# A change to a kernel

A Trainium2 kernel in raw Bass. Each change is traced through the code before it is run; then its result is given, and at the end why.

## The inputs

From the reference program:

~~~python
kernel_name = 'mk_decoder_preln_d4_seqx_r8_040d6f'
~~~

The reference program's inputs, by name, type and shape:

~~~text
x: float32 [8, 128, 128]
ctx_1024: float32 [8, 128, 128]
mask_BxS2_bf1: bool [8, 128]
L0_attn_ln_w: float32 [128]
L0_attn_ln_b: float32 [128]
L0_attn_W_in: float32 [128, 512]
L0_attn_conv_w: float32 [256, 1, 4]
L0_attn_conv_b: float32 [256]
L0_attn_W_xproj: float32 [256, 136]
L0_attn_W_dt: float32 [8, 256]
L0_attn_b_dt: float32 [256]
L0_attn_A_log: float32 [256, 64]
L0_attn_D: float32 [256]
L0_attn_W_out: float32 [256, 128]
L0_xattn_W_q: float32 [128, 128]
L0_xattn_W_kv: float32 [128, 256]
L0_xattn_W_c: float32 [128, 128]
L0_ffn_gate_weight: float32 [8, 128]
L0_ffn_w_gate: float32 [8, 64, 128]
L0_ffn_w_up: float32 [8, 64, 128]
L0_ffn_w_down: float32 [8, 128, 64]
L0_ffn_ws_gate: float32 [128, 128]
L0_ffn_ws_up: float32 [128, 128]
L0_ffn_ws_down: float32 [128, 128]
L1_attn_qkv_w: float32 [384, 128]
L1_attn_qkv_b: float32 [384]
L1_attn_proj_w: float32 [128, 128]
L1_attn_proj_b: float32 [128]
L1_attn_rel_pos_emb: float32 [255, 128]
L1_xattn_W: float32 [128, 256]
L1_xattn_b: float32 [128]
L1_ffn_Wg: float32 [128, 16]
L1_ffn_bg: float32 [16]
L1_ffn_bias: float32 [16]
L1_ffn_W1: float32 [16, 128, 256]
L1_ffn_b1: float32 [16, 256]
L1_ffn_W2: float32 [16, 256, 128]
L1_ffn_b2: float32 [16, 128]
L2_attn_wq: float32 [128, 128]
L2_attn_wk: float32 [128, 32]
L2_attn_wv: float32 [128, 32]
L2_attn_wo: float32 [128, 128]
L2_xattn_w_sim: float32 [384]
L2_xattn_b_sim: float32 [1]
L2_xattn_W_qv: float32 [512, 128]
L2_xattn_b_qv: float32 [128]
L2_ffn_ln1_w: float32 [128]
L2_ffn_ln1_b: float32 [128]
L2_ffn_ln2_w: float32 [128]
L2_ffn_ln2_b: float32 [128]
L2_ffn_Wqkv: float32 [128, 384]
L2_ffn_bqkv: float32 [384]
L2_ffn_Wo: float32 [128, 128]
L2_ffn_bo: float32 [128]
L2_ffn_gate_W: float32 [128, 8]
L2_ffn_fc1_w: float32 [8, 512, 128]
L2_ffn_fc1_b: float32 [8, 512]
L2_ffn_fc2_w: float32 [8, 128, 512]
L2_ffn_fc2_b: float32 [8, 128]
L3_attn_W_attn: float32 [128, 256]
L3_attn_b_attn: float32 [256]
L3_attn_W_k2: float32 [128, 128]
L3_attn_b_k2: float32 [128]
L3_attn_W_proj: float32 [128, 128]
L3_attn_b_proj: float32 [128]
L3_xattn_Wq: float32 [128, 128]
L3_xattn_bq: float32 [128]
L3_xattn_Wk: float32 [128, 128]
L3_xattn_bk: float32 [128]
L3_xattn_Wv: float32 [128, 128]
L3_xattn_bv: float32 [128]
L3_xattn_Wo: float32 [128, 128]
L3_xattn_bo: float32 [128]
L3_ffn_shared_up: float32 [512, 128]
L3_ffn_shared_gate: float32 [512, 128]
L3_ffn_shared_down: float32 [128, 512]
L3_ffn_routed_up: float32 [7, 512, 128]
L3_ffn_routed_gate: float32 [7, 512, 128]
L3_ffn_routed_down: float32 [7, 128, 512]
L3_ffn_router_w: float32 [7, 128]
~~~

## The kernel

This version passes the check below. Parts that the changes do not touch are left out, as marked.

~~~python
from contextlib import ExitStack
import numpy as np
import concourse.bass as bass
from concourse import mybir
F32 = mybir.dt.float32
BF16 = mybir.dt.bfloat16
U8 = mybir.dt.uint8
U32 = mybir.dt.uint32
I32 = mybir.dt.int32
ACT = mybir.ActivationFunctionType
ALU = mybir.AluOpType
AX = mybir.AxisListType
B, S, D = 8, 128, 128
T = B * S
# ... lines 15 to 25 left out
ROW = D + 2
BLOCKS = {"L1f": 31, "L2f": 23, "L3f": 22}
class Steps:
    def __init__(self, sem):
        self.sem, self.n, self.i, self.k = sem, 0, None, 0
# ... lines 31 to 37 left out
    def done(self, engine, instruction):
        engine.wait_ge(self.sem, self.inc(instruction))
# ... lines 40 to 47 left out
        self.sem, self.n, self.base = sem, 0, 0
    def by(self, n):
        self.n += n
        return n
    def at(self, n):
        return self.base + n
class Ring:
    def __init__(self, sem, depth, spare=0):
        self.sem, self.depth, self.spare = sem, depth, spare
# ... lines 57 to 62 left out
    table, at = {}, 0
# ... lines 64 to 67 left out
MAMBA = [("ident", 128), ("ln_w", 1), ("ln_b", 1), ("W_in", 2 * INNER), ("conv_w", IC * TAPS), ("conv_b", IC),
         ("W_xproj", IC * (RANK + 4 * STATE)), ("W_dt", INNER), ("b_dt", IC), ("A_log", IC * STATE), ("Dskip", IC),
         ("W_out", IC * D), ("pair_rows", 2 * QUADS), ("order", 128), ("alternate", 128)]
# ... lines 71 to 93 left out
class Model:
# ... lines 95 to 99 left out
        def sem(name):
            return ctx.enter_context(nc.semaphore(name))
# ... lines 102 to 151 left out
        self.sb, self.sem = sb, sem
        self.tallies = {}
    def tally(self, name):
        if name not in self.tallies:
            self.tallies[name] = Tally(self.sem(f"moe_{name}"))
        self.tallies[name].base = self.tallies[name].n
        return self.tallies[name]
# ... lines 159 to 167 left out
        at, n = ROWS_AT[name]
# ... lines 169 to 214 left out
class Norm:
# ... lines 216 to 224 left out
    def emit(self, block, complete=None):
# ... lines 226 to 228 left out
        def copy_turned(engine, half):
            out, in_ = m.XNT[:, half * HALF:(half + 1) * HALF], ps[:, half * HALF:(half + 1) * HALF]
            if engine is nc.vector:
# ... lines 232 to 280 left out
            copy_turned(nc.scalar, 1)
def project(nc, m, jobs):
    with ExitStack() as ctx:
        ps = [ctx.enter_context(nc.psum_tensor(f"proj_ps{m.n_proj}_{i}", [128, HALF], F32)) for i in range(4)]
        block = ctx.enter_context(nc.Block())
        base_p, base_e = m.n_proj, m.n_evac
        units = [(j, half) for j in range(len(jobs)) for half in range(T // HALF)]
        m.n_proj += len(units)
        m.n_evac += len(units)
        cols = lambda half: slice(half * HALF, (half + 1) * HALF)
        @block.tensor
        def _(pe):
            for u, (j, half) in enumerate(units):
                weights, sources = jobs[j][1:3]
                if u >= 4:
                    pe.wait_ge(m.evac, base_e + u - 3)
                for i, (w, s) in enumerate(zip(weights, sources)):
                    t = nc.tensor.matmul(ps[u % 4][0:w.shape[1], :], w, s[:, cols(half)], start=(i == 0),
                                         stop=(i == len(weights) - 1))
                t.then_inc(m.proj, 1)
        @block.scalar
        def _(act):
            for u, (j, half) in enumerate(units):
                out, weights, sources, bias, func = (*jobs[j], None)[:5]
                act.wait_ge(m.proj, base_p + u + 1)
                in_ = ps[u % 4][0:weights[0].shape[1], :]
                out = out(half) if callable(out) else out[:, cols(half)]
                if len(out.shape) == 3:
                    in_ = in_.rearrange("p (b s) -> p b s", b=out.shape[1])
                if bias is None:
                    c = nc.scalar.activation(out, in_, func or ACT.Copy)
                else:
                    c = nc.scalar.activation(out, in_, func or ACT.Identity, bias=bias)
                c.then_inc(m.evac, 1)
class Inputs:
    def __init__(self, nc, m, parts, v_source=None, v_weight=None, v_bias=None, turn=None, fresh=False):
# ... lines 317 to 330 stand in the diff
        if self.turn:
            self.swapped = [[sb(f"swapped{j}{half}", [128, B // 2, S]) for half in range(2)] for j in range(2)]
    @staticmethod
    def flat(bank):
        return bank.rearrange("p a b -> p (a b)")
    def at(self, j, half):
        return self.order.index((j, half)) + 1
    def out(self, j, half):
        return self.parts[j][0][:, half * HALF:(half + 1) * HALF]
    def product(self, pe, j, half):
        out, source, *weights = self.parts[j]
        source = source[:, half * HALF:(half + 1) * HALF]
        if self.turn:
            if half:
                pe.wait_ge(self.taken.sem, self.taken.at(self.at(j, 0)))
            for bank, weight in zip(self.pair[j], weights):
                t = self.nc.tensor.matmul(self.flat(bank), weight, source, start=True, stop=True)
        else:
            t = self.nc.tensor.matmul(self.flat(self.bank[j, half]), weights[0], source, start=True, stop=True)
        t.then_inc(self.made.sem, self.made.by(1))
    def values(self, half):
        for b in range(4 * half, 4 * half + 4):
            t = self.nc.tensor.matmul(self.value_bank[half][:, b % 4, :], self.v_source[:, b * S:(b + 1) * S],
                                      self.v_weight, start=True, stop=True)
        t.then_inc(self.values_made.sem, self.values_made.by(1))
    def take(self, dve, j, half):
        out = self.out(j, half).rearrange("p (b s) -> p b s", b=B // 2)
        dve.wait_ge(self.made.sem, self.made.at(self.at(j, half)))
        self.nc.vector.tensor_tensor(out, self.pair[j][0], self.turn[0](half), ALU.mult)
        self.nc.vector.tensor_tensor(self.swapped[j][half][:], self.pair[j][1], self.turn[1](half), ALU.mult
                                     ).then_inc(self.taken.sem, self.taken.by(1))
    def add(self, pool, j, half):
        out = self.out(j, half).rearrange("p (b s) -> p b s", b=B // 2)
# ... lines 364 to 369 stand in the diff
                                  ).then_inc(self.ready.sem, self.ready.by(1))
    def copy_values(self, engine, half):
        m = self.m
        engine.wait_ge(self.values_made.sem, self.values_made.at(half + 1))
        out = m.V[:, 4 * half:4 * half + 4, :, 0:DH]
        in_ = self.value_bank[half].rearrange("p b (h d) -> p b h d", h=H)
        if self.v_bias is not None:
            bias = self.v_bias.rearrange("p (h d) -> p h d", h=H).unsqueeze(1).to_broadcast([S, B // 2, H, DH])
            t = self.nc.vector.tensor_tensor(out, in_, bias, ALU.add)
        else:
            t = self.nc.scalar.activation(out, in_, ACT.Copy)
        t.then_inc(self.values_ready.sem, self.values_ready.by(1))
    def copy_rows(self):
        m = self.m
        self.nc.vector.tensor_copy(m.V[:, :, :, 0:DH], m.XN[:].rearrange("p b (h d) -> p b h d", h=H)
                                   ).then_inc(self.values_ready.sem, self.values_ready.by(2))
    def set_spare(self):
        m = self.m
# ... lines 388 to 394 stand in the diff
            pe.wait_ge(self.spare_set.sem, self.spare_set.at(2))
class Output:
    def __init__(self, nc, m, weight, bias_row=None, bias_times=1.0, target=None, norm=None):
        self.nc, self.m, self.weight, self.bias_row, self.bias_times = nc, m, weight, bias_row, bias_times
        self.Y = m.X if target is None else target
        self.norm = norm or (m.X, m.XN)
    def enter(self, call, ctx, sb, scores, PT):
        m = self.m
        self.OT = sb("OT", [D, T])
        self.turned_bank, self.sum_bank = scores[0:2], scores[2:4]
        self.turned, self.copied, self.projected = m.tally("o_turned"), m.tally("o_copied"), m.tally("o_projected")
        self.stage = Norm(self.nc, m, ctx, *self.norm, ps=PT[:].rearrange("p k j s -> p (k j s)"))
    def turn(self, b):
        t = self.nc.tensor.transpose(self.turned_bank[b // 4][:, b % 4, :], self.m.O[:, b, :], self.m.w("ident"))
        if b in (3, 6, 7):
            t.then_inc(self.turned.sem, self.turned.by(1))
    def copy(self, act, k):
        first, last = ((0, 4), (4, 7), (7, 8))[k]
        act.wait_ge(self.turned.sem, self.turned.at(k + 1))
        in_ = self.turned_bank[first // 4][:, first % 4:first % 4 + last - first, :]
        out = self.OT[:, first * S:last * S].rearrange("p (b s) -> p b s", s=S)
        self.nc.scalar.activation(out, in_, ACT.Copy).then_inc(self.copied.sem, self.copied.by(1))
    def project(self, b):
        t = self.nc.tensor.matmul(self.sum_bank[b // 4][:, b % 4, :], self.OT[:, b * S:(b + 1) * S], self.weight,
                                  start=True, stop=True)
        if b % 4 == 3:
            t.then_inc(self.projected.sem, self.projected.by(1))
    def wait_copied(self, pe, k):
        pe.wait_ge(self.copied.sem, self.copied.at(k + 1))
    def add_bias(self):
        self.m.dve_steps.inc(self.nc.vector.scalar_tensor_tensor(
            out=self.Y[:], in0=bcast_mid(self.bias_row, B), scalar=self.bias_times, in1=self.Y[:], op0=ALU.mult,
            op1=ALU.add))
    def add(self, dve, half):
        dve.wait_ge(self.projected.sem, self.projected.at(half + 1))
        if half == 0:
            dve.wait_ge(self.m.dve_steps.sem, self.m.dve_steps.n)
        bs = slice(4 * half, 4 * half + 4)
        return self.m.dve_steps.sem, self.m.dve_steps.inc(
            self.nc.vector.tensor_tensor(self.Y[:, bs, :], self.Y[:, bs, :], self.sum_bank[half], ALU.add))
def attend(nc, m, QT, KT, O, bias, beside=None, inputs=None, output=None, mixed=None):
    call = m.n_attn
    m.n_attn += 1
    U0, B0 = call * B * NG, call * B
    UNITS = B * NG
    with ExitStack() as ctx:
        sb = lambda name, shape, dt=F32: ctx.enter_context(nc.sbuf_tensor(f"{name}_a{call}", shape, dt))
        ps = lambda name, shape: ctx.enter_context(nc.psum_tensor(f"{name}{call}", shape, F32))
        KH = [sb(f"KH{i}", [D, HG, S]) for i in range(2)]
        shifted = [sb(f"shifted{i}", [S, HG, S]) for i in range(4)]
        PTs = [sb(f"PTs{i}", [S, HG, S]) for i in range(4)]
        POs = [sb(f"POs{i}", [128, NG, S]) for i in range(2)]
        nmax, rsum = sb("nmax", [S, 4, HG]), sb("rsum", [S, 2, H])
        score_banks = [ps(f"scores{i}_", [S, HG, S]) for i in range(4)]
        scores = [bank[:] for bank in score_banks]
        PTw = ps("PT", [S, 2, HG, S])
        PT = [PTw[:, i, :, :] for i in range(2)]
        PO_bank, back_bank = ps("PO", [128, NG, S]), ps("back", [S, NG, 128])
        PO, back = PO_bank[:], back_bank[:]
        if inputs is not None:
            inputs.enter(call, sb, scores, PT, PO, back)
        if output is not None:
            output.enter(call, ctx, sb, scores, PTw)
        block = ctx.enter_context(nc.Block())
        ident = m.w("ident")
        turned = inputs is not None and inputs.turn
        @block.gpsimd
        def _(pool):
            def mask_keys(b):
                if beside is not None and b >= 2:
                    beside(pool, b - 2)
                if b >= 2:
                    pool.wait_ge(m.scored, U0 + (b - 1) * NG)
                if inputs is not None and b % 4 == 0:
                    inputs.wait_ready(pool, 1, b // 4)
# ... lines 470 to 476 stand in the diff
                inputs.set_spare()
            mask_keys(1)
            if turned:
                inputs.add(pool, 0, 1)
                inputs.add(pool, 1, 1)
            for b in range(2, B):
                mask_keys(b)
        @block.tensor
        def _(pe):
            def add_bias(u):
                if u >= 4:
                    pe.wait_ge(m.exped, U0 + u - 3)
                elif u >= 2 and inputs is not None:
                    if inputs.v_source is not None:
                        pe.wait_ge(inputs.values_ready.sem, inputs.values_ready.at(u - 1))
                    else:
                        inputs.wait_ready(pe, 2, u - 2)
                for k, (w, x) in enumerate(bias(u % NG, u // NG)):
                    nc.tensor.matmul(scores[u % 4], w, x, start=(k == 0), stop=False)
            def score(u):
                g, b = u % NG, u // NG
                rows = slice(32 * g, 32 * g + 32)
                if g == 0:
                    pe.wait_ge(m.kh_ready, B0 + b + 1)
                    if inputs is not None and b % 4 == 0:
                        inputs.wait_ready(pe, 0, b // 4)
                nc.tensor.matmul(scores[u % 4], QT[rows, b * S:(b + 1) * S], KH[b % 2][rows, :, :], start=False,
                                 stop=True).then_inc(m.scored, 1)
            def turn(u):
                pe.wait_ge(m.exped, U0 + u + 1)
                if u >= 2:
                    pe.wait_ge(m.pt_copied, U0 + u - 1)
                elif turned:
                    pe.wait_ge(inputs.taken.sem, inputs.taken.at(inputs.at(0, 1)))
                for j in range(HG):
                    t = nc.tensor.transpose(PT[u % 2][:, j, :], shifted[u % 4][:, j, :], ident)
                t.then_inc(m.p_turned, 1)
            def weigh(u):
# ... lines 515 to 518 left out
                if g == 0 and inputs is not None:
                    if b == 0 and turned:
                        pe.wait_ge(inputs.taken.sem, inputs.taken.at(inputs.at(1, 1)))
# ... lines 522 to 538 left out
            if inputs is not None:
                for j, half in inputs.early:
# ... lines 541 to 556 left out
            for u in range(0, UNITS, 2):
                turn(u)
                turn(u + 1)
# ... lines 560 to 572 left out
            if output is not None:
                pe.wait_ge(m.out_done, B0 + 4)
                for b in range(4):
                    output.turn(b)
            weigh(UNITS - 2)
            weigh(UNITS - 1)
            if output is not None:
# ... lines 580 to 582 left out
                pe.wait_ge(m.out_done, B0 + 7)
                for b in range(4, 7):
                    output.turn(b)
            turn_back(B - 1)
            if output is not None:
                output.wait_copied(pe, 1)
                for b in range(4, 7):
                    output.project(b)
                pe.wait_ge(m.out_done, B0 + 8)
                output.turn(7)
                output.wait_copied(pe, 2)
                output.project(7)
        @block.vector
        def _(dve):
            def highest(u):
                if u >= 4:
                    dve.wait_ge(m.exped, U0 + u - 3)
                dve.wait_ge(m.scored, U0 + u + 1)
                nc.vector.tensor_reduce(nmax[:, u % 4, :], scores[u % 4], AX.X, ALU.min).then_inc(m.maxed, 1)
            def copy(u):
                dve.wait_ge(m.p_turned, U0 + u + 1)
                if u >= 4:
                    dve.wait_ge(m.weighed, U0 + u - 3)
                nc.vector.tensor_copy(PTs[u % 4][:], PT[u % 2]).then_inc(m.pt_copied, 1)
            def normalise(b):
                dve.wait_ge(m.turned_back, B0 + b + 1)
                po = back.rearrange("p g (j e) -> p (g j) e", j=HG)
                m.dve_steps.done(dve, nc.vector.reciprocal(rsum[:, b % 2, :], po[:, :, DH]))
                t = nc.vector.tensor_tensor(O[:, b, :].rearrange("p (h d) -> p h d", h=H), po[:, :, 0:DH],
                                            bcast_last(rsum[:, b % 2, :], DH), ALU.mult)
                if mixed is not None:
                    m.dve_steps.done(dve, t)
                    P, weight = mixed
                    t = nc.vector.scalar_tensor_tensor(out=P[:, b, :], in0=O[:, b, :], scalar=weight, in1=P[:, b, :],
                                                       op0=ALU.mult, op1=ALU.add)
                t.then_inc(m.out_done, 1)
# ... lines 619 to 626 stand in the diff
                    inputs.copy_values(dve, half)
            for u in range(4):
                highest(u)
            for u in range(0, UNITS, 2):
                copy(u)
                copy(u + 1)
                if u == 0 and turned:
                    inputs.take(dve, 1, 1)
                if u == 4 and output is not None and output.bias_row is not None:
                    output.add_bias()
                for k in (u + 4, u + 5):
                    if k < UNITS:
                        highest(k)
                if u % NG == 2 and u > NG:
                    normalise(u // NG - 1)
            normalise(B - 1)
        @block.scalar
        def _(act):
            def exp(u):
                if u >= 4:
                    act.wait_ge(m.p_turned, U0 + u - 3)
                act.wait_ge(m.maxed, U0 + u + 1)
                for j in range(HG):
                    t = nc.scalar.activation(shifted[u % 4][:, j, :], scores[u % 4][:, j, :], ACT.Exp, scale=-1.0,
                                             bias=nmax[:, u % 4, j:j + 1])
                t.then_inc(m.exped, 1)
            def evacuate(b):
                act.wait_ge(m.weighed, U0 + (b + 1) * NG)
                if b >= 2:
                    act.wait_ge(m.turned_back, B0 + b - 1)
                nc.scalar.activation(POs[b % 2][:], PO, ACT.Copy).then_inc(m.po_copied, 1)
            m.load_table(act, ACT.Exp)
            if inputs is not None and not turned:
                for j, half in inputs.early:
                    inputs.shift(act, j, half)
            if inputs is not None and inputs.v_source is not None and inputs.v_bias is None:
# ... lines 663 to 686 left out
        py = ctx.enter_context(nc.psum_tensor(f"tail_y{n}", [S, B, D], F32))
# ... lines 688 to 715 left out
        def add(dve, half):
            dve.wait_ge(m.proj, base_p + 3 + half)
            bs = slice(4 * half, 4 * half + 4)
            return m.dve_steps.sem, m.dve_steps.inc(
                nc.vector.tensor_tensor(Y[:, bs, :], Y[:, bs, :], py[:, bs, :], ALU.add))
# ... lines 721 to 723 left out
        py = ctx.enter_context(nc.psum_tensor(f"sum_y{m.n_proj}", [S, B, D], F32))
# ... lines 725 to 739 left out
        def add(dve, half):
            dve.wait_ge(m.proj, base + half + 1)
            bs = slice(4 * half, 4 * half + 4)
            return m.dve_steps.sem, m.dve_steps.inc(
                nc.vector.tensor_tensor(m.X[:, bs, :], m.X[:, bs, :], py[:, bs, :], ALU.add))
# ... lines 745 to 779 left out
def mamba_inputs(nc, m, u, gate, delta, du, A, A_pairs, D_order, B2, C2, Cz, du_stored, spread):
    with ExitStack() as ctx:
# ... lines 782 to 932 left out
        def _(pool):
# ... lines 934 to 942 left out
            for c in range(IC):
                nc.gpsimd.tensor_tensor(A_pairs[:, c, :, :, :].rearrange("p i j n -> p (i j) n"),
                                        bcast_mid(A[:, c, :], 2 * QUADS), bcast_last(m.w("pair_rows"), STATE), ALU.mult)
                nc.gpsimd.tensor_scalar(D_order[:, c, :], m.w("order"), m.w("Dskip")[:, c:c + 1], None, ALU.mult)
def scan_block(nc, m, u, gate, delta, du, A_pairs, D_order, B2, C2, Cz, du_stored, spread):
# ... lines 948 to 950 left out
    with ExitStack() as ctx:
# ... lines 952 to 959 left out
        py = decay[2][:].rearrange("p s i t -> p (s i) t")
# ... lines 961 to 974 left out
        gated, widened, loaded_first = m.sem("mamba_gated"), m.sem("mask_widened"), m.sem("loaded_first")
# ... lines 976 to 1017 left out
        def _(pe):
# ... lines 1019 to 1036 left out
            def gather(n, part):
                b = n // IC
                if part == 0:
# ... lines 1040 to 1043 left out
                for turn in range(TURNS[part], TURNS[part + 1]):
                    half = turn // 16
                    for i in range(4):
                        token = 64 * half + 16 * i + turn % 16
                        t = nc.tensor.matmul(Y[32 * i:32 * i + 32, n % 2, half, :], Cz[:, token, :],
                                             at_token[n % 2][:, :, token], start=(turn % 16 == 0), stop=(turn % 16 == 15))
                if part == 2:
# ... lines 1051 to 1076 left out
            for p in range(TILES // 2 + 5):
# ... lines 1078 to 1086 left out
                if p == TILES // 2 + 3:
                    pe.wait_ge(gated, 2)
# ... lines 1089 to 1091 left out
                if p == TILES // 2 + 4:
                    pe.wait_ge(gated, 4)
# ... lines 1094 to 1106 left out
            pe.wait_ge(gated, 5)
# ... lines 1108 to 1151 left out
        def gate_at(dve, c, first, end):
            at = slice(first * S, end * S)
            dve.wait_ge(y_copied, IC * (end - 1) + c + 1)
            nc.vector.tensor_tensor(du[:, c, at], du[:, c, at], gate[:, c, at], ALU.mult).then_inc(gated, 1)
        def add(dve, half):
            if half == 1:
                gate_at(dve, IC - 1, B - 1, B)
            dve.wait_ge(m.proj, base + half + 1)
            bs = slice(4 * half, 4 * half + 4)
            return m.dve_steps.sem, m.dve_steps.inc(
                nc.vector.tensor_tensor(m.X[:, bs, :], m.X[:, bs, :], py[:, bs, :], ALU.add))
# ... lines 1163 to 1187 left out
class Route:
    def __init__(self, nc, m, ctx, E, weight, kind, comb, rows=(), onehot=None, ps=None):
# ... lines 1190 to 1196 left out
        self.best, self.index = sb("best", [S, B, 8]), sb("index", [S, B, 8], U32)
        self.indexf, self.wt, self.tmp = sb("indexf", [S, B, 2]), sb("wt", [S, B, 2]), sb("tmp", [S, B])
        self.ps = ps if ps is not None else ctx.enter_context(nc.psum_tensor(f"logits{n}", [S, B, EP], F32))
    def emit(self, block):
        nc, m, n, E, EP, kind, comb = self.nc, self.m, self.n, self.E, self.EP, self.kind, self.comb
        val, eq, best, index, indexf = self.val, self.eq, self.best, self.index, self.indexf
# ... lines 1203 to 1205 left out
        def _(dve):
# ... lines 1207 to 1231 left out
            for b in range(B):
                k = steps.inc(nc.vector.max_index(index[:, b, :], best[:, b, :], val[:, b, :]))
            dve.wait_ge(steps.sem, k)
            steps.done(dve, nc.vector.tensor_copy(indexf[:], index[:, :, 0:2]))
# ... lines 1236 to 1281 left out
def sparse_stage(nc, m, layer, routed, FC, kind, func, weights, source, rows=(), b2=None, gated=False, last=False,
                 residual=None, affine=None):
    E, EP = routed, 16 if routed > 8 else 8
# ... lines 1285 to 1289 left out
    down = 2 * F if gated else F
    WIDTH = down + F + (0 if gated else FC)
    UPS, HIDS, LAG = (2, 3, 1) if gated else (3, 4, 2)
    TURNS = 2 if gated else 1
    XTS = 3
    BESIDE = 2 * FC if gated else 0
    N = EP * 16
    slots = m.dram[f"slots_{layer}"]
    results = m.dram["results"][0:2 * T + NB * 128, :]
    with ExitStack() as ctx:
        sb = lambda name, shape, dt=F32: ctx.enter_context(nc.sbuf_tensor(f"{name}_s{call}", shape, dt))
        bank = lambda name: ctx.enter_context(nc.psum_tensor(f"{name}_s{call}", [128, HALF], F32))
        sem = lambda name: m.tally(name)
        onehot = sb("onehot", [S, EP, 16], BF16)
        seen, place, count = sb("seen", [S, N]), sb("place", [S, EP, 16]), sb("count", [S, EP, 16])
        blocks, ends, first = sb("blocks", [S, EP]), sb("ends", [S, EP]), sb("first", [S, EP])
        slot, slot_i = sb("slot", [S, 16]), sb("slot_i", [S, 16], I32)
        past, expert, expert_i = sb("past", [1, NB, EP]), sb("expert", [1, NB]), sb("expert_i", [1, NB], I32)
        dead = [m.mamba_pack[:, 128:], m.small_pack[:, SMALL_AT["L0x_q"][0]:SMALL_AT[f"{layer}_router"][0]]]
        W = [space[:, i * WIDTH:(i + 1) * WIDTH] for space in dead for i in range(space.shape[1] // WIDTH)]
        W += [sb(f"W{i}", [128, WIDTH])[:] for i in range(2)]
        DEEP = len(W)
        hid = [sb(f"hid{i}", [128, FC, 128]) for i in range(HIDS)]
        rows_out = sb("rows_out", [S, 2, B, ROW])
        xs, XT = sb("xs", [128, NB, ROW]), [sb(f"XT{i}", [D, HALF]) for i in range(XTS)]
        back = sb("back", [S, 2, B, D])
        G = [bank(f"G{i}") for i in range(UPS)]
        turned_ps = [bank(f"turned{i}") for i in range(TURNS)]
        Y = [bank(f"Y{i}") for i in range(2)]
        if gated:
            U = [bank(f"U{i}") for i in range(2)]
            silu = [sb(f"silu{i}", [128, HALF]) for i in range(2)]
            shared = sb("shared", [128, WIDTH])
            shared_hid = [m.pos_bias[:].rearrange("p (c x) s -> p c (x s)", c=FC), sb("shared_hid", [128, FC, HALF])[:]]
            shared_loaded, shared_down = sem("shared_loaded"), sem("shared_down")
        else:
            comb, part, combT = sb("comb", [S, B, EP]), sb("part", [S, B, EP]), sb("combT", [EP, T])
            comb_ready, comb_turned, comb_copied, b2_done = (
                sem(n) for n in ("comb_ready", "comb_turned", "comb_copied", "b2_done"))
        begun = sem("begun")
# ... lines 1330 to 1336 stand in the diff
        turned, turned_copied, up_done, acted, hid_ready = (
            sem(n) for n in ("turned", "turned_copied", "up_done", "acted", "hid_ready"))
        downed, y_weighed, returned = (sem(n) for n in ("downed", "y_weighed", "returned"))
        brought = [sem(f"brought{half}_") for half in range(2)]
        combined = sem("combined")
        hidden = hid_ready if gated else acted
        steps = m.dve_steps
        rank = turned_ps[0]
        four = lambda t: t[:].rearrange("p (j d) -> p j d", j=4)
        halves = [slice(0, B // 2), slice(B // 2, B)]
        cols = lambda half: slice(half * HALF, (half + 1) * HALF)
        block = ctx.enter_context(nc.Block())
        if residual is not None:
            residual_added = sem("residual_added")
            @block.gpsimd
            def _(pool):
                nc.gpsimd.tensor_tensor(m.X[:], m.X[:], residual[:], ALU.add).then_inc(residual_added.sem, residual_added.by(1))
        route.emit(block)
        @block.sync
        def _(sp):
            def fetch(j):
                e = sp.value_load(expert_i[0:1, j:j + 1], min_val=0, max_val=E - 1)
                if j >= DEEP:
                    sp.wait_ge(downed.sem, downed.at(j - DEEP + 1))
                sp.dma_start(W[j % DEEP], weights[bass.ds(e, 1)].squeeze(0)).then_inc(w_loaded[j % DEEP].sem, w_loaded[j % DEEP].by(16))
            if gated:
                sp.dma_start(shared[:], weights[E]).then_inc(shared_loaded.sem, shared_loaded.by(16))
# ... lines 1364 to 1370 stand in the diff
            for j in range(DEEP, NB):
                fetch(j)
            sp.wait_ge(returned.sem, returned.at(16 * NB))
            for half in range(2):
                for k in range(2):
                    rows = m.dram["results"][k * T + half * HALF:k * T + (half + 1) * HALF, :]
                    sp.dma_start(back[:, k, halves[half], :], rows.rearrange("(b t) d -> t b d", t=S)
                                 ).then_inc(brought[half].sem, brought[half].by(16))
            if last:
                for half in range(2):
                    sp.wait_ge(combined.sem, combined.at(half + 1))
                    sp.dma_start(m.dram["out"][:, halves[half], :], m.X[:, halves[half], :]).then_inc(m.stored, 16)
        @block.gpsimd
        def _(pool):
            nc.gpsimd.tensor_copy(rows_out[:, :, :, D].bitcast(I32), m.w("numbers").rearrange("p (k b) -> p k b", k=2)
                                  ).then_inc(numbered.sem, numbered.by(1))
            pool.wait_ge(m.slots_set, 48)
            pool.wait_ge(numbered.sem, numbered.at(1))
            pool.wait_ge(copied_out.sem, copied_out.at(2))
            pool.wait_ge(weight_set.sem, weight_set.at(1))
            pool.wait_ge(placed.sem, placed.at(1))
# ... lines 1392 to 1399 stand in the diff
                nc.gpsimd.indirect_dma_start(results, bass.IndirectOffsetOnAxis(ap=number, axis=0), xs[:, j, 0:D], None
                                             ).then_inc(returned.sem, returned.by(16))
        @block.tensor
        def _(pe):
            def turn(q):
                pe.wait_ge(slots_loaded[q].sem, slots_loaded[q].at(16))
                if q >= TURNS:
                    pe.wait_ge(turned_copied.sem, turned_copied.at(q - TURNS + 1))
                for j in GROUPS[q]:
                    t = nc.tensor.transpose(turned_ps[q % TURNS][:, j % 4 * 128:(j % 4 + 1) * 128], xs[:, j, 0:D],
                                            m.w("ident"))
                t.then_inc(turned.sem, turned.by(1))
            def up(j):
                u = BESIDE + j
                pe.wait_ge(w_loaded[j % DEEP].sem, w_loaded[j % DEEP].at(16 * (j // DEEP + 1)))
                pe.wait_ge(turned_copied.sem, turned_copied.at(j // 4 + 1))
                if u >= UPS:
                    pe.wait_ge(hidden.sem, hidden.at(u - UPS + 1))
                x = XT[j // 4 % XTS][:, j % 4 * 128:(j % 4 + 1) * 128]
                for fc in range(FC):
                    at = slice(fc * 128, (fc + 1) * 128)
                    t = nc.tensor.matmul(G[u % UPS][:, at], W[j % DEEP][:, at], x, start=True, stop=True)
                for fc in range(FC if gated else 0):
                    at = slice(fc * 128, (fc + 1) * 128)
                    t = nc.tensor.matmul(U[u % UPS][:, at], W[j % DEEP][:, F + fc * 128:F + (fc + 1) * 128], x,
                                         start=True, stop=True)
                t.then_inc(up_done.sem, up_done.by(1))
            def to_down(j):
                pe.wait_ge(hidden.sem, hidden.at(BESIDE + j + 1))
                if j >= 2:
                    pe.wait_ge(y_weighed.sem, y_weighed.at(j - 1))
                for fc in range(FC):
                    t = nc.tensor.matmul(Y[j % 2][:, 0:D], hid[j % HIDS][:, fc, :],
                                         W[j % DEEP][:, down + fc * 128:down + (fc + 1) * 128],
                                         start=(fc == 0), stop=(fc == FC - 1))
                t.then_inc(downed.sem, downed.by(1))
# ... lines 1436 to 1442 left out
                t.then_inc(up_done.sem, up_done.by(1))
            def shared_to_down(half):
                pe.wait_ge(hid_ready.sem, hid_ready.at(FC * (half + 1)))
                for b in range(B // 2):
                    for fc in range(FC):
                        t = nc.tensor.matmul(four(Y[half])[:, b, :], shared_hid[half][:, fc, b * S:(b + 1) * S],
                                             shared[:, down + fc * 128:down + (fc + 1) * 128],
                                             start=(fc == 0), stop=(fc == FC - 1))
                t.then_inc(shared_down.sem, shared_down.by(1))
            if gated:
                pe.wait_ge(shared_loaded.sem, shared_loaded.at(16))
                for u in range(UPS):
                    shared_up(u)
            pe.wait_ge(steps.sem, route.onehot_value)
            chosen = onehot[:].rearrange("p e g -> p (e g)")
            nc.tensor.matmul(rank[:, 0:N], m.onesb[:], chosen, start=True, stop=True)
            nc.tensor.matmul(rank[:, N:2 * N], m.not_earlierb[:], chosen, start=True, stop=True).then_inc(ranked.sem, ranked.by(1))
            if gated:
                for u in range(UPS, 6):
                    shared_up(u)
                shared_to_down(0)
                for u in range(6, 2 * FC):
                    shared_up(u)
                shared_to_down(1)
                pe.wait_ge(begun.sem, begun.at(2))
            else:
                pe.wait_ge(comb_ready.sem, comb_ready.at(1))
                for b in range(B):
                    t = nc.tensor.transpose(norm.ps[0:EP, b * S:(b + 1) * S], comb[:, b, :], m.w("ident"))
                    if b % 4 == 3:
                        t.then_inc(comb_turned.sem, comb_turned.by(1))
                for b in range(B):
                    if b % 4 == 0:
                        pe.wait_ge(comb_copied.sem, comb_copied.at(b // 4 + 1))
                    t = nc.tensor.matmul(four(G[b // 4])[:, b % 4, :], combT[:, b * S:(b + 1) * S], b2, start=True,
                                         stop=True)
# ... lines 1479 to 1486 stand in the diff
                up(j)
                if j % 4 == 1 and j // 4 + 1 < len(GROUPS):
                    turn(j // 4 + 1)
                if j >= LAG:
                    to_down(j - LAG)
            for j in range(NB - LAG, NB):
                to_down(j)
        @block.scalar
        def _(act):
            for k in range(2):
                nc.scalar.activation(rows_out[:, k, :, 0:D], source[:], ACT.Copy).then_inc(copied_out.sem, copied_out.by(1))
            m.load_table(act, func)
            if gated:
                for u in range(BESIDE + NB):
                    act.wait_ge(up_done.sem, up_done.at(u + 1))
                    if u >= 2:
                        act.wait_ge(hid_ready.sem, hid_ready.at(u - 1))
                    nc.scalar.activation(silu[u % 2][:], G[u % UPS][:], func).then_inc(acted.sem, acted.by(1))
            else:
                for half in range(2):
                    act.wait_ge(comb_turned.sem, comb_turned.at(half + 1))
                    nc.scalar.activation(combT[:, cols(half)], norm.ps[0:EP, cols(half)], ACT.Copy
                                         ).then_inc(comb_copied.sem, comb_copied.by(1))
                for j in range(NB):
                    act.wait_ge(up_done.sem, up_done.at(j + 1))
                    if j >= HIDS:
                        act.wait_ge(downed.sem, downed.at(j - HIDS + 1))
                    for fc in range(FC):
                        t = nc.scalar.activation(hid[j % HIDS][:, fc, :], G[j % UPS][:, fc * 128:(fc + 1) * 128], func,
                                                 bias=W[j % DEEP][:, down + F + fc:down + F + fc + 1])
                    t.then_inc(acted.sem, acted.by(1))
        @block.vector
        def _(dve):
            iota = m.w("iota16")
            nc.vector.tensor_copy(rows_out[:, :, :, D + 1], route.wt[:].rearrange("p b k -> p k b")
                                  ).then_inc(weight_set.sem, weight_set.by(1))
            seen3 = seen[:].rearrange("p (e g) -> p e g", g=16)
            dve.wait_ge(ranked.sem, ranked.at(1))
# ... lines 1525 to 1538 left out
            nc.vector.tensor_copy(slot_i[:], slot[:]).then_inc(placed.sem, placed.by(1))
# ... lines 1540 to 1542 left out
            nc.vector.tensor_scalar(expert_i[:], expert[:], float(E - 1), None, ALU.min).then_inc(listed.sem, listed.by(1))
# ... lines 1544 to 1561 left out
            def begin(half, done):
                dve.wait_ge(done.sem, done.at(half + 1))
                x = m.X[:, halves[half], :]
                source = Y if gated else G
                nc.vector.tensor_tensor(x, x, four(source[half]), ALU.add).then_inc(begun.sem, begun.by(1))
            if gated:
# ... lines 1568 to 1572 left out
            else:
                oh = onehot[:].rearrange("p e (k b) -> p k b e", k=2)
                v = steps.inc(nc.vector.tensor_tensor(comb[:], oh[:, 0], bcast_last(route.wt[:, :, 0], EP), ALU.mult))
                v = steps.inc(nc.vector.tensor_tensor(part[:], oh[:, 1], bcast_last(route.wt[:, :, 1], EP), ALU.mult))
                dve.wait_ge(steps.sem, v)
                nc.vector.tensor_tensor(comb[:], comb[:], part[:], ALU.add).then_inc(comb_ready.sem, comb_ready.by(1))
# ... lines 1579 to 1583 left out
            for j in range(NB):
                if gated:
# ... lines 1586 to 1617 left out
        at = lambda c: slice(c * 128, (c + 1) * 128)
# ... lines 1619 to 1679 left out
def cross_attention0(nc, m):
    m.V = m.sb("V", [S, B, H, 32])
    m.pos_parts = [m.sb(f"pos_part{k}", [S, H, S], BF16) for k in range(3)]
    with ExitStack() as ctx:
# ... lines 1684 to 1686 left out
        inputs = Inputs(nc, m, [(QT, m.XNT, m.w("L0x_q"), m.w("L0x_qs")), (KT, m.CT, m.w("L0x_k"), m.w("L0x_ks"))],
                        m.CT, m.w("L0x_v"), turn=(four(m.masked_cos), four(m.masked_sin)), fresh=True)
# ... lines 1689 to 1691 left out
        def split_bias(pool, k):
# ... lines 1693 to 1696 left out
            elif k < 4:
                part = m.pos_parts[k - 1]
                m.pool_steps.done(pool, nc.gpsimd.tensor_copy(part[:], m.pos_bias[:]))
                if k < 3:
                    m.pool_steps.done(pool, nc.gpsimd.tensor_tensor(m.pos_bias[:], m.pos_bias[:], part[:],
                                                                    ALU.subtract))
        attend(nc, m, QT, KT, m.O, bias=hidden, beside=split_bias, inputs=inputs, output=Output(nc, m, m.w("L0x_o")))
def attention1(nc, m):
    with ExitStack() as ctx:
        sb = lambda name, shape, dt=F32: ctx.enter_context(nc.sbuf_tensor(f"{name}_a1", shape, dt))
        QT, KT = sb("QT", [D, T]), sb("KT", [D, T])
        inputs = Inputs(nc, m, [(QT, m.XNT, m.w("L1a_q"), m.w("L1a_bq")), (KT, m.XNT, m.w("L1a_k"), m.w("L1a_bk"))],
                        m.XNT, m.w("L1a_v"), m.row("L1a_bv"))
        attend(nc, m, QT, KT, m.O,
               bias=lambda g, b: [(m.flipb[:], part[:, g * HG:(g + 1) * HG, :]) for part in m.pos_parts],
# ... lines 1712 to 1719 left out
def attention2(nc, m):
    with ExitStack() as ctx:
        sb = lambda name, shape, dt=F32: ctx.enter_context(nc.sbuf_tensor(f"{name}_a2", shape, dt))
        QT, KT = sb("QT", [D, T]), sb("KT", [D, T])
        inputs = Inputs(nc, m, [(QT, m.XNT, m.w("L2a_q"), m.w("L2a_qs")), (KT, m.XNT, m.w("L2a_k"), m.w("L2a_ks"))],
                        m.XNT, m.w("L2a_v"),
                        turn=[lambda half, t=t: bcast_mid(m.w(t), B // 2) for t in ("rope2c", "rope2s")])
# ... lines 1727 to 1838 left out
        inputs = Inputs(nc, m, [(QT, m.XNT, m.w("L2f_q"), m.w("L2f_bq")), (KT, m.XNT, m.w("L2f_k"), m.w("L2f_bk"))],
                        m.XNT, m.w("L2f_v"), m.row("L2f_bv"))
# ... lines 1841 to 1850 left out
        inputs = Inputs(nc, m, [(QT, m.XNT, m.w("L3a_q"), m.w("L3a_bq")), (KT, m.XNT, m.w("L3a_k"), m.w("L3a_bk")),
                                (K2T, m.XNT, m.w("L3a_k2"), m.w("L3a_bk2"))])
# ... lines 1853 to 1872 left out
def autocorrelation3(nc, m):
    steps = m.dve_steps
    TOP = 4
    with ExitStack() as outer:
        sb = lambda name, shape, dt=F32: outer.enter_context(nc.sbuf_tensor(f"{name}_x3", shape, dt))
        fq, fq_swapped, fk, fv = (sb(name, [S, T]) for name in ("fq", "fq_swapped", "fk", "fv"))
        same, swapped = sb("same", [S, T]), sb("swapped", [S, T])
        sums, sums_swapped = sb("sums", [S, B * H]), sb("sums_swapped", [S, B * H])
        corr, best, index = sb("corr", [128, S]), sb("best", [128, 8]), sb("index", [128, 8], U32)
# ... lines 1882 to 1891 left out
        with nc.Block() as block:
            @block.vector
            def _(dve):
# ... lines 1895 to 1897 left out
                v2 = tt(swapped[:], fq_swapped[:], fk[:], ALU.mult)
# ... lines 1899 to 1901 left out
                v["sums"] = steps.inc(nc.vector.tensor_reduce(sums_swapped[:], heads(swapped), AX.X, ALU.add))
# ... lines 1903 to 1906 left out
                steps.done(dve, nc.vector.max_index(index[:], best[:], corr[:]))
                steps.done(dve, nc.vector.tensor_copy(indexf[:], index[:, 0:TOP]))
# ... lines 1909 to 1923 left out
                tt(heads(swapped), heads(fv), bcast_last(pw[:, 256:384], DH), ALU.mult)
# ... lines 1925 to 1940 left out
        project(nc, m, [(m.O[:].rearrange("p b d -> p (b d)"), [m.w("roll_same"), m.w("roll_swapped")],
                         [same[:], swapped[:]], None)])
# ... lines 1943 to 1990 left out
def ffn3_stage(nc, m):
    sparse_stage(nc, m, "L3f", 7, 4, "softmax_all", ACT.Silu, m.dram["L3f_w"], m.XN, gated=True, last=True)
# ... lines 1993 to 2014 left out
    for name, (at, n) in table.items():
# ... lines 2016 to 2018 left out
def host_arrays(i):
# ... lines 2020 to 2025 left out
    row, at = 32 * g + 8 * q + 4 * j + r, 64 * j + 32 * (g // 2) + 8 * q + 4 * (g % 2) + r
    order = np.zeros(128, np.int64)
    order[at.ravel()] = row.ravel()
    order_all = np.concatenate([order, 128 + order])
    a["order"] = (np.arange(128)[:, None] == order).astype(np.float32)
# ... lines 2031 to 2160 left out
~~~

## The check

Each version is built for the chip and then run in the instruction-level simulator with its race detector on. The run must end, and the outputs must be finite and agree with the reference within bounds. A version can fail by a data race, a semaphore race, a deadlock, NaN or inf, wrong values, a read of memory that it has not written, or a refusal by the build. The simulator fills memory that was never written with NaN and refuses most reads of bytes that still belong to an earlier tile.

## Change 1, to the kernel above

~~~diff
--- before.py
+++ after.py
@@ -317,14 +317,18 @@
         self.nc, self.m, self.parts, self.turn, self.fresh = nc, m, parts, turn, fresh
         self.v_source, self.v_weight, self.v_bias = v_source, v_weight, v_bias
         self.early = [(0, 0), (1, 0)] + [(j, half) for j in range(2, len(parts)) for half in range(2)]
+        if turn:
+            self.early = [(1, 0), (0, 0)]
         self.late = [(0, 1), (1, 1)]
         self.order = self.early + self.late
+        self.ready_order = [part for part in self.order if not turn or part != (0, 0)]
     def enter(self, call, sb, scores, PT, PO, back):
         m = self.m
         self.PT, self.PO, self.back = PT, PO, back
         self.made, self.taken, self.ready = m.tally("in_made"), m.tally("in_taken"), m.tally("in_ready")
         self.values_made, self.values_ready, self.spare_set = (
             m.tally("values_made"), m.tally("values_ready"), m.tally("spare_set"))
+        self.queries_added = m.tally("queries_added")
         self.bank = {(0, 0): PT[0], (1, 0): PT[1], (0, 1): PO, (1, 1): back, (2, 0): scores[2], (2, 1): scores[3]}
         self.pair = [(PT[0], PT[1]), (PO, back)]
         self.value_bank = scores[2:4]
@@ -364,6 +368,11 @@
         pool.wait_ge(self.taken.sem, self.taken.at(self.at(j, half)))
         self.nc.gpsimd.tensor_tensor(out, out, self.swapped[j][half][:], ALU.add
                                      ).then_inc(self.ready.sem, self.ready.by(1))
+    def add_queries(self, dve):
+        out = self.out(0, 0).rearrange("p (b s) -> p b s", b=B // 2)
+        dve.wait_ge(self.taken.sem, self.taken.at(self.at(0, 0)))
+        self.nc.vector.tensor_tensor(out, out, self.swapped[0][0][:], ALU.add
+                                     ).then_inc(self.queries_added.sem, self.queries_added.by(1))
     def shift(self, act, j, half):
         act.wait_ge(self.made.sem, self.made.at(self.at(j, half)))
         self.nc.scalar.activation(self.out(j, half), self.flat(self.bank[j, half]), ACT.Identity, bias=self.parts[j][3]
@@ -388,7 +397,10 @@
         for at, value in ((slice(DH, DH + 1), 1.0), (slice(DH + 1, None), 0.0)):
             self.nc.gpsimd.memset(m.V[:, :, :, at], value).then_inc(self.spare_set.sem, self.spare_set.by(1))
     def wait_ready(self, engine, j, half):
-        engine.wait_ge(self.ready.sem, self.ready.at(self.at(j, half)))
+        if self.turn and (j, half) == (0, 0):
+            engine.wait_ge(self.queries_added.sem, self.queries_added.at(1))
+        else:
+            engine.wait_ge(self.ready.sem, self.ready.at(self.ready_order.index((j, half)) + 1))
     def wait_values(self, pe, half):
         pe.wait_ge(self.values_ready.sem, self.values_ready.at(half + 1))
         if self.fresh and half == 0:
@@ -470,7 +482,6 @@
                 nc.gpsimd.tensor_tensor(KH[b % 2][:], bcast_mid(KT[:, b * S:(b + 1) * S], HG),
                                         bcast_last(m.w("head_mask"), S), ALU.mult).then_inc(m.kh_ready, 1)
             if turned:
-                inputs.add(pool, 0, 0)
                 inputs.add(pool, 1, 0)
             mask_keys(0)
             if inputs is not None and inputs.fresh:
@@ -619,8 +630,9 @@
             if inputs is not None and inputs.v_source is None:
                 inputs.copy_rows()
             if turned:
+                inputs.take(dve, 1, 0)
                 inputs.take(dve, 0, 0)
-                inputs.take(dve, 1, 0)
+                inputs.add_queries(dve)
                 inputs.take(dve, 0, 1)
             elif inputs is not None and inputs.v_bias is not None:
                 for half in range(2):
@@ -1330,7 +1342,8 @@
         norm = None if last else Norm(nc, m, ctx, m.X, m.XN)
         route = Route(nc, m, ctx, E, m.w(f"{layer}_router"), kind, None, rows, onehot,
                       Y[0][:, 0:B * EP].rearrange("p (b e) -> p b e", b=B))
-        ranked, placed, listed, scattered = (sem(n) for n in ("ranked", "placed", "listed", "scattered"))
+        ranked, placed, listed = (sem(n) for n in ("ranked", "placed", "listed"))
+        scattered, last_scattered = sem("scattered"), sem("last_scattered")
         numbered, copied_out, weight_set = sem("numbered"), sem("copied_out"), sem("weight_set")
         slots_loaded = [sem(f"slots_loaded{q}_") for q in range(len(GROUPS))]
         w_loaded = [sem(f"w_loaded{i}_") for i in range(DEEP)]
@@ -1364,7 +1377,8 @@
             sp.wait_ge(listed.sem, listed.at(1))
             for j in range(min(DEEP, NB)):
                 fetch(j)
-            sp.wait_ge(scattered.sem, scattered.at(16 * 16))
+            sp.wait_ge(scattered.sem, scattered.at(16 * 12))
+            sp.wait_ge(last_scattered.sem, last_scattered.at(16 * 4))
             for q, js in enumerate(GROUPS):
                 rows = slots[js[0] * 128:(js[-1] + 1) * 128, :].rearrange("(j p) d -> p j d", p=128)
                 sp.dma_start(xs[:, js[0]:js[-1] + 1, :], rows).then_inc(slots_loaded[q].sem, slots_loaded[q].by(16))
@@ -1392,8 +1406,9 @@
             for b in range(B):
                 for k in range(2):
                     g = k * B + b
+                    done = scattered if b < 6 else last_scattered
                     nc.gpsimd.indirect_dma_start(slots, bass.IndirectOffsetOnAxis(ap=slot_i[:, g:g + 1], axis=0),
-                                                 rows_out[:, k, b, :], None).then_inc(scattered.sem, scattered.by(16))
+                                                 rows_out[:, k, b, :], None).then_inc(done.sem, done.by(16))
             for j in range(NB):
                 pool.wait_ge(y_weighed.sem, y_weighed.at(j + 1))
                 number = xs[:, j, D:D + 1].bitcast(I32)
@@ -1479,8 +1494,8 @@
                     if b % 4 == 3:
                         t.then_inc(b2_done.sem, b2_done.by(1))
                 pe.wait_ge(begun.sem, begun.at(2))
-            pe.wait_ge(scattered.sem, scattered.at(16 * 16))
-            for i in range(14):
+            pe.wait_ge(scattered.sem, scattered.at(16 * 12))
+            for i in range(4 if gated else 14):
                 nc.tensor.matmul(Y[1][:], m.identb[:], m.q_mask[:, 0:4 * S], start=True, stop=True)
             turn(0)
             for j in range(NB):
~~~

### Trace

1. Hunks in order.
- `Inputs.__init__`: with `turn`, `early` becomes [(1,0),(0,0)]. New `ready_order` drops (0,0).
- `enter`: new tally `queries_added`.
- New `add_queries` on the vector engine: adds `swapped[0][0]` into half 0 of QT.
- `wait_ready`: (0,0) waits on `queries_added`; the others use `ready_order`.
- Pool: `inputs.add(pool, 0, 0)` is removed.
- Vector: takes run (1,0), (0,0), `add_queries`, (0,1).
- `sparse_stage`: tally `last_scattered`; 12 scatters count on `scattered`, 4 on `last_scattered`. SP waits for both and PE only for the first. Dummy matmuls into `Y[1]` become 4 when gated, else 14.

2. Indices under `turn`. `order` = [(1,0),(0,0),(0,1),(1,1)], so `at` gives 1, 2, 3, 4. `ready_order` = [(1,0),(0,1),(1,1)], giving 1, 2, 3. Without `turn` the filter keeps every part, so the wait numbers match the old ones.

3. `made` counts. The early loop walks `inputs.early`; its body and the late products are in left-out lines. `product` increments `made` by 1 in emission order, so (1,0) makes 1 and (0,0) makes 2. `take(dve,1,0)` waits for 1 and `take(dve,0,0)` for 2. The late list is unchanged, at 3 and 4. Had the takes kept their old order, `taken` value 1 would have meant the wrong part. The diff swaps both lists together, so the numbers name the right parts.

4. PSUM reuse. Product (0,1) rewrites `PT[0]`, `PT[1]` after `taken.at(self.at(j, 0))`, now 2. It is met by the second multiply of take (0,0), issued after the first on the same engine. ScalarE, VectorE and GpSimdE queues are strict FIFO according to the Trainium skill, but issue order alone is not the argument here: does value 2 also cover the first multiply? The pool formerly consumed the first multiply's output through this same increment, and the skill describes the next vector operation as not starting until the pipe drains, except where it is not held. Both multiplies read PSUM and write SBUF from partition 0, so no new kind of pair arises; the change moves only which value names it. Product (1,1) rewrites `PO` and `back` after value 1, from take (1,0), in the same form.
The first transposes wait for `at(0,1)` = 3, before writing PT. The first `weigh` waits for `at(1,1)` = 4, before writing PO. Both values come after the reads of those banks.

5. Is the new vector add safe against the multiplies just in front of it? A same-engine read after write needs a semaphore, by the Trainium skill's warning on DRAIN. `add_queries` has `dve.wait_ge(self.taken.sem, self.taken.at(self.at(0, 0)))`, which is 2, met only when take (0,0)'s second multiply completes. That multiply writes `swapped[0][0]`, and the `out` multiply in front of it is older still. Operands are SBUF tensors `[128, 4, 128]` in fp32, all from partition 0; the op is legal on this engine. Both inputs have been written under these names. No quadrant mismatch arises.

6. QT readers. `score(0)` and `score(1)` are the first; at g=0, b=0 the PE calls `inputs.wait_ready(pe, 0, 0)`, which now waits `queries_added` ≥ base+1. For b=1 to 3, PE has already passed it. At b=4, `wait_ready(pe, 0, 1)` needs `ready` ≥ 2, which the pool reaches after (1,0) and then (0,1). Middle trip b=5 needs nothing more.

7. KT readers. Pool order is add (1,0) → ready 1, `mask_keys(0)`, `mask_keys(1)`, add (0,1) → 2, add (1,1) → 3. `mask_keys(0)` waits for 1, `mask_keys(4)` for 3. Could another increment meet `ready` = 1? With turn, all increments come from the pool in order, and each add waits for its own `taken` value. The removed pool add carried a wait for `taken` of (0,0); no later pool read uses QT half 0, so nothing loses it.

8. Second call (attention2). `tally` sets base to n at `enter`. `ready` grows by 3 rather than 4 in a turned call through `by`, and `queries_added` by 1. Bases follow the actual counts.

9. Cycle question: vector performs take (1,0), take (0,0), `add_queries`, then take (0,1), which waits for made 3. PE's (0,1) needs taken 2, already emitted. If PE places score(0) before the late products, it needs `queries_added`, whose inputs are taken 2 only, and `kh_ready`, which needs ready 1. Take (1,1) sits after `copy(0)`, `copy(1)`, which need p_turned, needing taken 3. No edge comes back to `add_queries`.

10. Scatter counts. b=0..5, k=0,1: 12 DMAs, 192 on `scattered`. b=6,7: 4 DMAs, 64 on `last_scattered`. SP waits for 192 and 64, both full totals, so no partial count can be met by another DMA's engines; the skill says only the complete count means landed data. All 16 scatters therefore precede the first `xs` load.

11. PE waits for 192 only. What did its older 256 protect? After it PE writes `Y[1]` dummies, which touch no slots or `rows_out`. `turn(0)` waits `slots_loaded[0]`, which SP issues only after both scatter waits. Thus slot rows are never read early through the shorter PE wait.

12. `Y[1]` conflict: when gated, `begin` reads `Y[half]`, and PE passes `begun.at(2)` first. When not gated, `begin` reads G, and PE also passes `begun.at(2)`. Later `to_down(1)` uses start=True on the same in-order engine. Four dummies instead of 14 change no value.

13. Any stale 256 wait would hang, as `scattered` now rises by only 192. Printed waiters are SP and PE, both changed; lines 1586-1617 are left out. Two more semaphores are allocated; the sum cannot be formed from printed lines.

14. Weighing: no printed line shows a race, cycle or wrong count. The riskiest new access is the vector add of `swapped[0][0]` into QT, closed by its wait on `taken` 2, with PE's read closed by `queries_added`. A pass is forecast, with the semaphore total and hidden lines as the residue.

Verdict before the run: it passes the check (chance of passing: 90 in 100).

### Result

The version passed the check. It also gave the right result on a Trainium2 chip.

## Why change 1 passed

A near version failed with a semaphore race:

~~~text
SemaphoreRace: PE (I-9130) waits for semaphore $212 moe_scattered >= 208, which can be met by Pool (I-8934) (incremented it to 16), Pool (I-8937) (incremented it to 32), Pool (I-8940) (incremented it to 48), Pool (I-8943) (incremented it to 64), Pool (I-8946) (incremented it to 80), Pool (I-8949) (incremented it to 96), Pool (I-8952) (incremented it to 112), Pool (I-8955) (incremented it to 128), Pool (I-8958) (incremented it to 144), Pool (I-8961) (incremented it to 160), Pool (I-8964) (incremented it to 176), Pool (I-8967) (incremented it to 192), Pool (I-8970) (incremented it to 208) and also by Pool (I-8943) (incremented it to 64), Pool (I-8946) (incremented it to 80), Pool (I-8949) (inc [cut]
~~~

From that version to this one:

~~~diff
--- before.py
+++ after.py
@@ -1343,5 +1343,6 @@
         route = Route(nc, m, ctx, E, m.w(f"{layer}_router"), kind, None, rows, onehot,
                       Y[0][:, 0:B * EP].rearrange("p (b e) -> p b e", b=B))
-        ranked, placed, listed, scattered = (sem(n) for n in ("ranked", "placed", "listed", "scattered"))
+        ranked, placed, listed = (sem(n) for n in ("ranked", "placed", "listed"))
+        scattered, last_scattered = sem("scattered"), sem("last_scattered")
         numbered, copied_out, weight_set = sem("numbered"), sem("copied_out"), sem("weight_set")
         slots_loaded = [sem(f"slots_loaded{q}_") for q in range(len(GROUPS))]
@@ -1377,5 +1378,6 @@
             for j in range(min(DEEP, NB)):
                 fetch(j)
-            sp.wait_ge(scattered.sem, scattered.at(16 * 16))
+            sp.wait_ge(scattered.sem, scattered.at(16 * 12))
+            sp.wait_ge(last_scattered.sem, last_scattered.at(16 * 4))
             for q, js in enumerate(GROUPS):
                 rows = slots[js[0] * 128:(js[-1] + 1) * 128, :].rearrange("(j p) d -> p j d", p=128)
@@ -1405,6 +1407,7 @@
                 for k in range(2):
                     g = k * B + b
+                    done = scattered if b < 6 else last_scattered
                     nc.gpsimd.indirect_dma_start(slots, bass.IndirectOffsetOnAxis(ap=slot_i[:, g:g + 1], axis=0),
-                                                 rows_out[:, k, b, :], None).then_inc(scattered.sem, scattered.by(16))
+                                                 rows_out[:, k, b, :], None).then_inc(done.sem, done.by(16))
             for j in range(NB):
                 pool.wait_ge(y_weighed.sem, y_weighed.at(j + 1))
@@ -1492,5 +1495,5 @@
                         t.then_inc(b2_done.sem, b2_done.by(1))
                 pe.wait_ge(begun.sem, begun.at(2))
-            pe.wait_ge(scattered.sem, scattered.at(16 * 13))
+            pe.wait_ge(scattered.sem, scattered.at(16 * 12))
             for i in range(4 if gated else 14):
                 nc.tensor.matmul(Y[1][:], m.identb[:], m.q_mask[:, 0:4 * S], start=True, stop=True)
~~~

The riskiest spot is PE waiting before all 16 scatters are done. PE needs only a count, `pe.wait_ge(scattered.sem, scattered.at(16 * 12))`, and passes it while later scatters may still be in flight.

What keeps it sound is `done = scattered if b < 6 else last_scattered`. For b = 0 to 5 and two k, 12 DMAs raise `scattered` by 192, the whole of it for the call. The other 4 raise `last_scattered` by 64. SP waits for both full totals before it loads `xs`.

In the near version one semaphore took all 16 increments, 256, and PE waited at `16 * 13` = 208. The message reports that wait: `moe_scattered >= 208` can be met by the first 13 Pool increments "and also by" a second set, printed from I-8943, the fourth increment, on. The rest is cut, but 208 takes 13 of the 16 increments, so a set without the first three must hold the last three. The deciding rule, from the Trainium skill's DMA page, is that DMAs finish independently, so a partial count of a semaphore shared by DMAs in flight together does not say which have landed. The near version's SP wait at 256 was a full total and is not named in what is printed.

The PE wait leads to matmuls into `Y[1]` and then `turn(0)`, which waits for `slots_loaded`. The near version on a chip: not run.

The trace in hindsight. Step 10 decided it: 12 × 16 = 192 and 4 × 16 = 64 are each a semaphore's whole count. Recounts hold: `order` gives 1 to 4, `ready_order` 1 to 3, and `ready` rises by 3 in a turned call.

Step 4's cover of the first multiply by the second's increment leans partly on earlier use of the same increment and is not fully proved there. Step 3 rested on the left-out product loop, and step 13 on left-out lines and an unformed semaphore total. The pass settles for the simulator that the semaphores fit, no stale 256 wait hangs, and the checker sees no race in the new vector add; the chip run gave right values.

To carry over. When a wait on a semaphore raised by several DMAs in flight is made shorter, check that every increment of that semaphore which the wait does not count is ordered after the wait or after the increments that it counts, and that any DMA for which neither holds counts on a separate one.
